# A change to a kernel

A Trainium2 kernel in Tile. Each change is traced through the code before it is run; then its result is given, and at the end why.

## The inputs

From the reference program:

~~~python
kernel_name = 'mk_decoder_preln_d2_seqx_r8_2ca469'
~~~

The reference program's inputs, by name, type and shape:

~~~text
x: float32 [8, 256, 256]
ctx_2048: float32 [8, 64, 256]
mask_BxSx4224_bf0: bool [8, 256, 528]
L0_attn_wq: float32 [256, 256]
L0_attn_bq: float32 [256]
L0_attn_wk: float32 [256, 256]
L0_attn_bk: float32 [256]
L0_attn_wv: float32 [256, 256]
L0_attn_bv: float32 [256]
L0_attn_wo: float32 [256, 256]
L0_attn_bo: float32 [256]
L0_xattn_wq: float32 [256, 256]
L0_xattn_wk: float32 [256, 256]
L0_xattn_wv: float32 [256, 256]
L0_xattn_wo: float32 [256, 256]
L0_ffn_router_weight: float32 [8, 256]
L0_ffn_w_in: float32 [8, 1024, 256]
L0_ffn_w_out: float32 [8, 256, 512]
L0_ffn_bias: float32 [256]
L1_attn_Wq: float32 [16, 256, 16]
L1_attn_bq: float32 [16, 16]
L1_attn_Wk: float32 [4, 256, 16]
L1_attn_bk: float32 [4, 16]
L1_attn_Wv: float32 [4, 256, 16]
L1_attn_bv: float32 [4, 16]
L1_xattn_Wq: float32 [256, 256]
L1_xattn_bq: float32 [256]
L1_xattn_Wkv: float32 [256, 512]
L1_xattn_bkv: float32 [512]
L1_xattn_Wp: float32 [256, 256]
L1_xattn_bp: float32 [256]
L1_ffn_w_router: float32 [256, 16]
L1_ffn_we1: float32 [16, 256, 128]
L1_ffn_we3: float32 [16, 256, 128]
L1_ffn_we2: float32 [16, 128, 256]
L1_ffn_ws1: float32 [256, 512]
L1_ffn_ws3: float32 [256, 512]
L1_ffn_ws2: float32 [512, 256]
~~~

## The kernel

This version passes the check below. Parts that the changes do not touch are left out, as marked.

~~~python
from contextlib import ExitStack
import numpy as np
import concourse.bass as bass
import concourse.tile as tile
from concourse import mybir
from concourse._compat import with_exitstack
from concourse.masks import make_causal_mask, make_identity
F32 = mybir.dt.float32
F32R = mybir.dt.float32r
BF16 = mybir.dt.bfloat16
F16 = mybir.dt.float16
U32 = mybir.dt.uint32
I32 = mybir.dt.int32
# ... lines 14 to 17 left out
AX = mybir.AxisListType
PSUM = bass.MemoryType.PSUM
DRAM = bass.MemoryType.DRAM
P = 128
B, S, D = 8, 256, 256
M = 64
H, HD = 16, 16
GQ = 4
G = 4
GT = B * S // G
NT = GT // P
BG = B // G
KD = D // P
E0, K0, H0 = 8, 2, 512
E1, K1, H1, HS1 = 16, 4, 128, 512
# ... lines 33 to 41 left out
def decoder(ctx: ExitStack, tc: tile.TileContext, t: dict, out: bass.AP):
    nc = tc.nc
    const = ctx.enter_context(tc.tile_pool(name="const", bufs=1))
# ... lines 45 to 47 left out
    small = ctx.enter_context(tc.tile_pool(name="small", bufs=4))
    dram_rows = ctx.enter_context(tc.tile_pool(name="rows", bufs=1, space=DRAM))
# ... lines 50 to 57 left out
    def open_psum(phase, name, same=(), **banks):
        of_tag.clear()
        for tag, bufs in banks.items():
            psum[tag] = phase.enter_context(
                tc.tile_pool(name=f"ps_{tag}_{name}", bufs=bufs, space=PSUM)
            )
        of_tag.update({tag: "mm" for tag in same})
    def in_psum(tag, shape, name, dtype=F32):
# ... lines 66 to 69 left out
    def turned(shape, name, dtype=F32):
# ... lines 71 to 92 left out
    def load_row(name, src):
        row = const.tile([P, src.shape[-1]], F32, tag=name, name=name)
        nc.sync.dma_start(row, src.partition_broadcast(P))
        return row
    def load_cols(name, src):
        cols = const.tile(list(src.shape), F32, tag=name, name=name)
        nc.sync.dma_start(cols, src)
        return cols
    def high(dst, src, scale=1.0, bias=None):
        if bias is not None:
            nc.scalar.activation(dst, src, AF.Identity, bias=bias, scale=float(scale))
        elif scale != 1.0:
            nc.scalar.mul(dst, src, float(scale))
        else:
            nc.scalar.copy(dst, src)
    def low(dst, src, h, scale=1.0, bias=None):
        h = h.bitcast(F32)
        if bias is not None:
            assert scale == 1.0
            nc.vector.scalar_tensor_tensor(dst, src, bias, h, ALU.add, ALU.subtract)
        elif scale != 1.0:
            nc.vector.scalar_tensor_tensor(dst, src, float(scale), h, ALU.mult, ALU.subtract)
        else:
            nc.vector.tensor_tensor(dst, src, h, ALU.subtract)
    def load_split(name, src, scale=1.0):
        n = src.shape[-1]
# ... lines 119 to 133 left out
    ident = const.tile([P, P], F32, tag="ident", name="ident")
# ... lines 135 to 137 left out
    ident4 = const.tile([P, 4, P], BF16, tag="ident4", name="ident4")
    nc.gpsimd.tensor_copy(ident4, ident.unsqueeze(1).to_broadcast([P, 4, P]))
    ident_bf = ident4[:, 0]
    causal4 = const.tile([P, 4, P], BF16, tag="causal4", name="causal4")
    nc.gpsimd.tensor_copy(causal4, causal.unsqueeze(1).to_broadcast([P, 4, P]))
    causal_bf = causal4[:, 0]
    ones = const.tile([P, P], BF16, tag="ones", name="ones")
    nc.vector.memset(ones, 1.0)
    one_row = const.tile([1, P], F32R, tag="one_row", name="one_row")
# ... lines 147 to 154 stand in the diff
    pos_i = const.tile([P, S], I32, tag="pos_i", name="pos_i")
# ... lines 156 to 163 stand in the diff
        ct = pool.tile([P, KD, B * M], F32, tag="ctx_t", name=f"ctx_t_{name}", bufs=1)
        for k in range(KD):
            tp = turned([P, B, M], f"ctx_t_{name}{k}")
            for b in range(B):
                nc.tensor.transpose(tp[:, b, :], kv[:, b, k * P : (k + 1) * P], ident[:M, :M])
# ... lines 169 to 171 left out
    def norm_pairs(first, n_tiles, name, rows=None, on_pool=False, bank="tp"):
        name = f"{name}_{first}"
        g, at = divmod(first, NT)
        xg = xs[g][:, at : at + n_tiles, :]
        stats = small.tile([P, NT, 6], F32, tag="stats", name=f"stats_{name}")
        mv = small.tile([P, NT, 2], F32, tag="mv", name=f"mv_{name}")
# ... lines 178 to 180 left out
        rstd = small.tile([P, NT], F32, tag="rstd", name=f"rstd_{name}")
        some = slice(0, n_tiles)
        with tc.high_priority(offset=SOON):
            nc.gpsimd.tensor_scalar(rstd[:, some], mv[:, some, 1], EPS, None, ALU.add)
            nc.gpsimd.tensor_tensor(rstd[:, some], rstd[:, some], minus_half[:, some], ALU.pow)
            if on_pool:
                shift = small.tile([P, NT], F32, tag="nshift", name=f"nshift_{name}")
                nc.gpsimd.tensor_tensor(shift[:, some], mv[:, some, 0], rstd[:, some], ALU.mult)
                nc.gpsimd.tensor_scalar(shift[:, some], shift[:, some], -1.0, None, ALU.mult)
        for n in range(0, n_tiles, 2):
            if rows is None:
                xn = shared.tile([P, 2, D], F32, tag="xn", name=f"xn_{name}{n}")
            else:
                xn = rows[:, n : n + 2, :D]
            tp = in_psum(bank, [P, KD, 2, P], f"tpx_{name}{n}")
            for i in range(2):
                col = slice(n + i, n + i + 1)
                if on_pool:
                    nc.gpsimd.tensor_scalar(
                        xn[:, i, :], xg[:, n + i, :], rstd[:, col], shift[:, col],
                        ALU.mult, ALU.add,
                    )
                else:
                    nc.vector.tensor_scalar(
                        xn[:, i, :], xg[:, n + i, :], mv[:, col, 0], rstd[:, col],
                        ALU.subtract, ALU.mult,
# ... lines 207 to 209 left out
            yield n, tp.rearrange("p k i q -> p k (i q)")
    def normalised2(first, n_tiles, name, pool, bufs=2, on_pool=False):
        shape = [P, KD, n_tiles * P]
        xh = pool.tile(shape, F32R, tag="xh", name=f"xh_{name}{first}", bufs=bufs)
        xl = pool.tile(shape, F32R, tag="xl", name=f"xl_{name}{first}", bufs=bufs)
        for n, tp in norm_pairs(first, n_tiles, name, None, on_pool):
            cols = slice(n * P, (n + 2) * P)
# ... lines 217 to 244 left out
    STACKED = ((0, 0, 0, 1, 1, 2), (0, 1, 2, 0, 1, 0))
    ALIBI_ROW = 6 * HD
    RING = 3
    def stacked(st, parts, heads, b, which):
        rows = parts.rearrange("c (d h) s -> (c d) h s", h=heads)
        at = 0
        while at < 6:
            first = STACKED[which][at]
# ... lines 253 to 279 left out
    def split_values(work, name, g, x2, w2, row, heads):
# ... lines 281 to 284 left out
        for n in range(0, NT, per):
            ps = product([P, per, n_ch], f"v_{name}{g}{n}")
            for i in range(per):
                project2(ps[:, i], x2, w2, tile_cols(n + i), slice(None))
            f = work.tile([P, per, heads, HD], F32, tag="vf", name=f"vf_{name}{g}{n}", bufs=2)
            nc.vector.tensor_tensor(
                f.rearrange("p n h d -> p n (h d)"), ps,
                row.unsqueeze(1).to_broadcast([P, per, n_ch]), ALU.add,
            )
            for part in range(3):
                dst = v[:, n : n + per, :, part * HD : (part + 1) * HD]
                nc.scalar.copy(dst, f)
                if part < 2:
                    nc.gpsimd.tensor_tensor(f, f, dst, ALU.subtract)
            yield
        return v
    def attention(name, work, ring, top_row, ahead, kv_head, finish, each_slot=None):
# ... lines 302 to 304 left out
        def prepare(g):
            x = yield from ahead(g, qk)
            values[g] = x
        def load(s):
            g, b = divmod(s, BG)
            while g not in qk:
                wanted[0] = max(wanted[0], g)
                next(every)
            scr_q, scr_k, k_heads = qk[g]
            stacked(ring[s % RING][0], scr_q, H, b, 0)
            stacked(ring[s % RING][1], scr_k, k_heads, b, 1)
        def maxima(s, c):
            tag = f"{name}{s}{c}"
            qst, kst = ring[s % RING]
# ... lines 319 to 321 left out
            def head(ps, h, qi, first):
                nc.tensor.matmul(
                    ps, qst[:top_row, h, qi * P : (qi + 1) * P],
                    kst[:top_row, kv_head(h), : (qi + 1) * P], start=first, stop=False,
# ... lines 326 to 330 left out
            nc.vector.tensor_reduce(nm[:, 0, HU * c : HU * (c + 1)], sc, AX.X, ALU.max, negate=True)
            for i in range(2):
                h = HU * c + 2 * i
                sc = bank(f"{tag}b{i}").rearrange("p (h k) -> p h k", k=S)
# ... lines 335 to 341 stand in the diff
            tag = f"{name}{s}"
            nm = nms.pop(s)
            parts = work.tile([P, 2, 2, H], BF16, tag="nmp", name=f"nmp_{tag}", bufs=2)
            nc.vector.tensor_scalar(parts[:, :, 0], nm, LN_UP, None, ALU.add)
            nc.vector.scalar_tensor_tensor(
                parts[:, :, 1], nm, LN_UP, parts[:, :, 0], ALU.add, ALU.subtract
# ... lines 348 to 353 left out
            rows = work.tile([2 * H, 2, P], BF16, tag="nmr", name=f"nmr_{tag}", bufs=2)
            nc.scalar.copy(rows, tp)
            nc.sync.dma_start(
                ring[s % RING][0][top_row : top_row + 2], rows.rearrange("r q t -> r (q t)")
            )
        def weights(s, c):
            tag = f"{name}{s}{c}"
            qst, kst = ring[s % RING]
            e = work.tile([P, 3, 512], F32, tag="e", name=f"e_{tag}", bufs=2)
            def head(ps, h, ki, first):
                nc.tensor.matmul(
                    ps, kst[: top_row + 2, kv_head(h), ki * P : (ki + 1) * P],
                    qst[: top_row + 2, h, ki * P :], start=first, stop=False,
                )
            for i in range(2):
                sc = bank(f"{tag}c{i}")
                view = sc.rearrange("p (h q) -> p h q", q=S)
# ... lines 371 to 382 left out
            nc.vector.tensor_tensor(et[:, 1, :2], e[:, :2], et[:, 0, :2], ALU.subtract)
            nc.gpsimd.tensor_tensor(et[:, 1, 2], e[:, 2], et[:, 0, 2], ALU.subtract)
            ets[s, c] = et
        def outputs(s, c):
# ... lines 387 to 391 left out
            for j in range(HU):
                at = (j % 2) * S
                k0 = et[:, :, j // 2]
                for qi in range(2):
                    terms = [(k0[:, i, at + qi * P : at + (qi + 1) * P], 0) for i in range(2)]
# ... lines 397 to 407 left out
            rz = small.tile([P, 2, HU], F32, tag="rz8", name=f"rz_{tag}")
            nc.vector.reciprocal(rz, a[:, :, :, VP - 1])
            o = os[s][:, :, HU * c : HU * (c + 1), :]
            nc.gpsimd.tensor_tensor(o, a[:, :, :, 0:HD], a[:, :, :, HD : 2 * HD], ALU.add)
            nc.gpsimd.tensor_tensor(o, o, a[:, :, :, 2 * HD : 3 * HD], ALU.add)
# ... lines 413 to 419 stand in the diff
                    yield
                yield from prepare(g)
        every = all_prepared()
        load(0)
        load(1)
        units = [(s, c) for s in range(B) for c in range(NU)]
# ... lines 426 to 429 left out
        for i in range(len(units) + LAG + 3):
            wanted[0] = max(wanted[0], (i + AHEAD) // (BG * NU) + 1)
# ... lines 432 to 439 left out
            if i % NU == LAG % NU and 2 <= (i + NU - LAG % NU) // NU < B:
                load((i + NU - LAG % NU) // NU)
            if u := of(i - LAG - 1):
                outputs(*u)
            if (u := of(i - LAG - 2)) and u[1] == NU - 1:
                o = os.pop(u[0])
# ... lines 446 to 452 stand in the diff
        for k in range(KD):
            nc.tensor.transpose(tp[:, k, :], flat[:, tile_cols(k)], ident)
        ot = [
            shared.tile([P, KD, P], F32R, tag=f"ot{i}", name=f"ot{i}_{name}") for i in range(2)
        ]
        high(ot[0], tp)
        low(ot[1], tp, ot[0])
# ... lines 460 to 487 stand in the diff
                instruction.ins, o.ins.name,
                mybir.DependencyInfo(mybir.DependencyClass.Sync, mybir.DependencyReason.DATA),
                reason="rows in DRAM",
            )
    def scatter(group, members, dst, rows, src, limit):
        r = nc.gpsimd.indirect_dma_start(
# ... lines 494 to 503 stand in the diff
        def __init__(self, m, pool, weights, bufs, each=None, on_pool=False):
            self.m, self.pool, self.weights = m, pool, weights
            self.bufs, self.each, self.on_pool = bufs, each, on_pool
# ... lines 507 to 528 stand in the diff
                for c in range(KD):
                    nc.tensor.matmul(
                        lg[:, n, :], xt[:, c, tile_cols(n)], self.weights[:, c, :],
                        start=(c == 0), stop=(c == KD - 1),
                    )
            logits = small.tile([P, NS, e], F32, tag=f"logits{e}", name=f"logits_{tag}")
            nc.vector.tensor_copy(logits, lg)
            yield
            index = small.tile([P, NS, 8], U32, tag="index", name=f"index_{tag}")
            for n in range(NS):
# ... lines 539 to 553 stand in the diff
            cum = pool.tile([P, NS + 1, e], BF16, tag="cum", name=f"cum_{tag}")
            if self.cum is None:
                nc.vector.memset(cum[:, 0], 0.0)
            else:
                nc.vector.tensor_copy(cum[:, 0], self.cum[:, NS])
            self.cum = cum
            for n in range(NS):
                nc.vector.tensor_tensor(cum[:, n + 1], cum[:, n], sent[:, n], ALU.add)
            yield
            before = in_psum("rt", [P, NS, e], f"before_{tag}")
            flat = before.rearrange("p n e -> p (n e)")
            nc.tensor.matmul(
                flat, earlier, sent.rearrange("p n e -> p (n e)"), start=True, stop=False
            )
            nc.tensor.matmul(
# ... lines 569 to 576 stand in the diff
            )
            slot = pool.tile([P, NS, k], F32, tag="slot", name=f"slot_{tag}")
            nc.vector.tensor_reduce(slot, hot, AX.X, ALU.add)
            slot_i = pool.tile([P, NS, k], I32, tag="slot_i", name=f"slot_i_{tag}")
            nc.vector.tensor_copy(slot_i, slot)
            for n in range(NS):
# ... lines 583 to 589 stand in the diff
                self.each(s, xt)
        def gates(self, scale):
            k, name = self.m.k, self.m.name
            shape = [P, T // P, k]
            w = const.tile(shape, F32, tag=f"w_{name}", name=f"w_{name}")
            nc.vector.tensor_tensor(
                w, self.top[:, :, :k], self.top[:, :, 0:1].to_broadcast(shape), ALU.subtract
            )
            nc.scalar.activation(w, w, AF.Exp)
            z = const.tile([P, T // P, 1], F32, tag=f"z_{name}", name=f"z_{name}")
            nc.vector.tensor_reduce(z.rearrange("p n o -> p (n o)"), w, AX.X, ALU.add)
            nc.vector.reciprocal(z, z)
            if scale != 1.0:
                nc.vector.tensor_scalar(z, z, scale, None, ALU.mult)
            nc.vector.tensor_tensor(w, w, z.to_broadcast(shape), ALU.mult)
            return w
    def steps_of(router, pool):
        m = router.m
# ... lines 608 to 618 stand in the diff
            nc.vector.tensor_copy(until[1][:, :by], until[0][:, :by])
            nc.vector.tensor_tensor(
                until[1][:, by:], until[0][:, by:], until[0][:, : e - by], ALU.add
# ... lines 622 to 661 stand in the diff
            raw = []
            for part in parts:
                r = pool.tile([P, 1024], F32, tag="wraw", name=f"wraw_{tag}_{part.start}", bufs=4)
                nc.sync.dma_start(
                    r[:, : part.stop - part.start],
# ... lines 667 to 679 stand in the diff
                low(w2[1][:, part], r, w2[0][:, part])
            w_in = [a[:, : 2 * KD * n_in].rearrange("p (k n) -> p k n", k=KD) for a in w2]
            w_out = [a[:, 2 * KD * n_in :].rearrange("p (c n) -> p c n", n=D) for a in w2]
            tp = turned([P, KD, 2, P], f"tpx_{tag}")
            for i in range(2):
                for k in range(KD):
                    nc.tensor.transpose(tp[:, k, i, :], xr[:, i, tile_cols(k)], ident)
            x2 = [pool.tile([P, KD, TS], F32R, tag=f"xt{i}", name=f"xt{i}_{tag}", bufs=deep) for i in range(2)]
            flat = tp.rearrange("p k i q -> p k (i q)")
            high(x2[0], flat)
            low(x2[1], flat, x2[0])
            h2 = [pool.tile([P, chunks, TS], F32R, tag=f"ht{i}", name=f"ht{i}_{tag}", bufs=deep) for i in range(2)]
            per = min(2, chunks)
            for c in range(0, chunks, per):
                pair = [psum[a].tile([P, per, TS], F32, tag=a, name=f"{a}_{tag}{c}") for a in ("ha", "hb")]
                for i in range(per):
                    for a in range(2):
                        project2(
                            pair[a][:, i], w_in, x2,
                            slice(a * n_in + (c + i) * P, a * n_in + (c + i + 1) * P), slice(None),
# ... lines 700 to 702 left out
            for i in range(2):
                project2(y[:, i], h2, w_out, tile_cols(i), slice(None), range(chunks))
            ys = pool.tile([P, 2, D], F32, tag="ys", name=f"ys_{tag}", bufs=2)
            at = nc.scalar.copy(ys, y)
            if each_step:
                each_step(s, at)
            for i in range(2):
                scatter(
                    f"from_{m.name}", m.gathered, m.y, to[:, i : i + 1].bitcast(U32),
                    ys[:, i, :], T * m.k,
                )
    def gated2(dst, pair, pool, name):
        shape = list(pair[0].shape)
        sil = pool.tile(shape, F32, tag="sil", name=f"sil_{name}")
        nc.scalar.activation(sil, pair[0], AF.Silu)
        nc.vector.tensor_tensor(sil, sil, pair[1], ALU.mult)
        high(dst[0], sil)
        low(dst[1], sil, dst[0])
    def combine(m, pool, gates, bufs, last=None):
        for s in range(B):
            y = pool.tile([P, NS, m.k, D], F32, tag="rows", name=f"yc_{m.name}{s}", bufs=bufs)
            r = nc.sync.dma_start(
                y.rearrange("p n k d -> p n (k d)"),
                m.y[s * S * m.k : (s + 1) * S * m.k].rearrange("(n p k) d -> p n (k d)", p=P, k=m.k),
            )
            after(r, m.gathered)
            for i in range(NS):
                g, n = divmod(s * NS + i, NT)
                for j in range(m.k):
                    nc.vector.scalar_tensor_tensor(
                        xs[g][:, n, :], y[:, i, j, :], gates[:, s * NS + i, j : j + 1], xs[g][:, n, :],
                        ALU.mult, ALU.add,
                    )
                if last:
                    last(g, n)
    def load_router(name, src, e):
        r = const.tile([P, KD, e], F32, tag=name, name=name)
# ... lines 740 to 742 left out
    r1 = load_router("r1", t["l1_router"], E1)
    shared_rows = dram_rows.tile([B, P, KD * S], F32, tag="shared_x", name="shared_x")
    def shared_x(s, xt):
        nc.sync.dma_start(shared_rows[s], xt.rearrange("p k t -> p (k t)"))
    l0_bq4 = const.tile([P, KD], F32, tag="l0_bq4", name="l0_bq4")
    nc.vector.tensor_scalar(l0_bq4, l0_bq, 0.25, None, ALU.mult)
    def attention_ring(pool, k_heads, top_row):
        ring = []
        for i in range(RING):
            st = []
            for name, heads in (("qst", H), ("kst", k_heads)):
                st.append(pool.tile([P, heads, S], BF16, tag=f"{name}{i}", name=f"{name}{i}", bufs=1))
            nc.gpsimd.dma_start(st[1][top_row : top_row + 2], t["ones"][:, :k_heads])
            ring.append(st)
        return ring
    with ExitStack() as phase:
        pool = phase.enter_context(tc.tile_pool(name="a0", bufs=2))
        open_psum(phase, "a0", sc=4, tp=2, mm=2)
        ring = attention_ring(pool, H, ALIBI_ROW + 6)
        for st in ring:
            for i in range(2):
                nc.gpsimd.dma_start(st[i][ALIBI_ROW : ALIBI_ROW + 6], t["alibi"][i])
        def ahead0(g, qk):
            x2 = normalised2(g * NT, NT, "a0", pool, 1)
            add_row(g, l0_bo)
            yield
            scr_q = yield from split_heads(pool, "a0", g, x2, l0_wq, l0_bq4, KD, P, 1)
            scr_k = yield from split_heads(pool, "a0", g, x2, l0_wk, l0_bk, KD, P, 0)
            qk[g] = scr_q, scr_k, H
            return (yield from split_values(pool, "a0", g, x2, l0_wv, l0_bv, H))
        def finish0(s, qi, o):
            g, n = divmod(2 * s + qi, NT)
# ... lines 775 to 782 stand in the diff
    )
    ctx_parts = [dram_rows.tile([D, B * M], F32, tag=f"ctx{i}", name=f"ctx_part{i}") for i in range(2)]
    with ExitStack() as phase:
        keep = phase.enter_context(tc.tile_pool(name="x0_keep", bufs=1))
        open_psum(phase, "x0", sc=3, tp=2, mm=2, rt=1)
        SK = S + M
        ctx_th, ctx_tl = (
            keep.tile([P, KD, B * M], F32R, tag=f"ctx_t{i}", name=f"ctx_t{i}") for i in "hl"
        )
        ctx_kvs = [keep.tile([M, B, D], F32R, tag=f"ctx_kv{i}", name=f"ctx_kv{i}") for i in range(2)]
        with tc.tile_pool(name="x0_first", bufs=1) as pool:
# ... lines 794 to 801 left out
        router0 = Router(moe0, pool, r0, 2)
        def two_parts(shape, tag, name):
            return [pool.tile(shape, F32R, tag=f"{tag}{i}", name=f"{name}_{i}") for i in range(2)]
        def split2(dst, src, at):
            high(at(dst[0]), src)
            low(at(dst[1]), src, at(dst[0]))
        def ahead_x0(g):
            x2 = normalised2(g * NT, NT, "x0", pool, 2)
            yield
            qt = two_parts([P, KD, GT], "qt", f"qtx{g}")
            kt = two_parts([P, KD, BG, SK], "kt", f"ktx{g}")
            for c in range(KD):
                ps = product([P, GT], f"qx_{g}{c}")
                project2(ps, x_wq, x2, tile_cols(c), slice(None))
                split2(qt, ps, lambda a: a[:, c, :])
                yield
                ps = product([P, BG, S], f"kx_{g}{c}")
                project2(ps, x_wk, x2, tile_cols(c), slice(None))
                split2(kt, ps, lambda a: a[:, c, :, :S])
                for i, src in enumerate((ctx_th, ctx_tl)):
                    nc.gpsimd.tensor_copy(
                        kt[i][:, c, :, S:],
# ... lines 824 to 826 left out
                yield
            v = two_parts([P, NT, D], "vx", f"vx{g}")
            for n in range(NT):
                ps = product([P, D], f"vx_{g}{n}")
                project2(ps, x2, x_wv, tile_cols(n), slice(None))
                split2(v, ps, lambda a: a[:, n, :])
                yield
            return qt, kt, v
        ready, live = {}, {}
        def first(s):
            g, b = divmod(s, BG)
            tag = f"x0{g}{b}"
            qt, kt, _ = ready[g]
            nm = small.tile([P, 2], F32, tag="nm", name=f"nm_{tag}")
            e = pool.tile([P, 2, SK], F32, tag="ex", name=f"e_{tag}")
            z = small.tile([P, 2], F32, tag="z", name=f"z_{tag}")
            for qi in range(2):
                sc = bank(f"{tag}{qi}")[:, :SK]
                q0 = b * S + qi * P
# ... lines 846 to 859 stand in the diff
        def second(s):
            g, b = divmod(s, BG)
            tag = f"x0{g}{b}"
            e, rz = live.pop(s)
            et = two_parts([P, 3, S], "etx", f"et_{tag}")
            for i in range(3):
                rows = P if i < 2 else M
                tp = turned([P, 2, P], f"tp_{tag}{i}")
                for qi in range(2):
                    nc.tensor.transpose(
                        tp[:rows, qi, :], e[:, qi, i * P : i * P + rows], ident
                    )
                split2(et, tp[:rows].rearrange("p q t -> p (q t)"), lambda a: a[:rows, i, :])
            live[s] = et, rz
        def third(s):
# ... lines 875 to 878 left out
            ot = two_parts([P, KD, S], "otx", f"ot_{tag}")
            for c in range(KD):
                av = product([P, S], f"av_{tag}{c}")
# ... lines 882 to 891 left out
            for qi in range(2):
                ps = product([P, D], f"wo_{tag}{qi}")
                project2(ps, ot, x_wo, tile_cols(qi), slice(None))
                n = 2 * b + qi
                nc.vector.scalar_tensor_tensor(
                    xs[g][:, n, :], ps, rz[:, qi : qi + 1], xs[g][:, n, :], ALU.mult, ALU.add
                )
        def all_prepared():
            for g in range(G):
                ready[g] = yield from ahead_x0(g)
        STEPS = 9
        every = all_prepared()
        for _ in range(STEPS + 1):
            next(every)
        todo = []
        for i in range(B + 2):
            if i < B:
                first(i)
            if 0 <= i - 1 < B:
                second(i - 1)
            if 0 <= i - 2 < B:
                third(i - 2)
                todo.append(router0.sequence(i - 2))
            for j in range(5):
                if j + (i + 1) % 2 < 5:
                    advance(every)
                if todo and next(todo[0], todo) is todo:
# ... lines 919 to 922 left out
    warm = const.tile([P, 1], F32, tag="warm", name="warm")
    nc.scalar.activation(warm, minus_half[:, :1], AF.Silu)
    split_pool.close()
    with ExitStack() as phase:
        pool = phase.enter_context(tc.tile_pool(name="f0", bufs=2))
# ... lines 928 to 939 stand in the diff
    l1_wk = load_split("l1_wk", t["l1_wk"])
    l1_wv = load_split("l1_wv", t["l1_wv"])
    l1_bq = load_cols("l1_bq", t["l1_bq"])
    l1_bk = load_cols("l1_bk", t["l1_bk"])
    l1_bv = load_row("l1_bv", t["l1_bv"])
    nc.vector.tensor_scalar(l1_bq, l1_bq, 0.25, None, ALU.mult)
    NM = B * M // P
# ... lines 947 to 954 left out
    def load_row2(name, src, scale=1.0):
        raw = keep.tile([1, D], F32, tag=f"{name}_raw", name=f"{name}_raw")
        nc.sync.dma_start(raw, src.unsqueeze(0))
# ... lines 958 to 969 left out
    scr_k = dram_rows.tile([2 * D, B * M], F32, tag="scr_k", name="scr_k")
    scr_q = {}
    def scale_and_inverse(amax, shape, name):
        s = small.tile(shape, F32, tag="qs", name=f"qs_{name}")
        nc.vector.tensor_scalar(s, amax, 1.0 / 127.0, 1e-8, ALU.mult, ALU.max)
        rs = small.tile(shape, F32, tag="qrs", name=f"qrs_{name}")
        nc.vector.reciprocal(rs, s)
        return s, rs
    def quantised_rows(scr, cols, name, ps_of, sign=1.0):
# ... lines 979 to 981 left out
        amax = small.tile([P, H], F32, tag="amax", name=f"amax_{name}")
        nc.vector.tensor_reduce(amax, yh, AX.X, ALU.max, apply_absolute_value=True)
        s, rs = scale_and_inverse(amax, [P, H], name)
        yield
        nc.gpsimd.tensor_tensor(yh, yh, per_head(rs), ALU.mult)
        nc.vector.tensor_scalar(y, y, ROUND, ROUND, ALU.add, ALU.subtract)
        nc.gpsimd.tensor_tensor(yh, yh, per_head(s), ALU.mult)
        yield
# ... lines 990 to 1006 left out
    def contexts(pool):
# ... lines 1008 to 1018 left out
        for c in range(KD):
# ... lines 1020 to 1034 left out
            nc.vector.tensor_tensor(parts[:, 1, :], yv, parts[:, 0, :], ALU.subtract)
            yield
            for part in range(2):
# ... lines 1038 to 1044 left out
                yield
# ... lines 1046 to 1055 left out
        yield
    attended = [0]
    asked = [0]
    def queries():
        for s in range(B):
            while attended[0] <= s:
                yield
            x2 = normalised2(s * NS, NS, "x1", asks, 1, True)
            for i in range(NS):
                g, n = divmod(s * NS + i, NT)
                nc.gpsimd.tensor_tensor(xs[g][:, n], xs[g][:, n], y_bp, ALU.add)
            yield
            for i in range(NS):
                tn = s * NS + i
                def ps_of(i=i, tn=tn):
                    ps = product([P, D], f"q_{tn}")
                    project2(ps, x2, y_wq, tile_cols(i), slice(None), row=y_bq)
                    return ps
                scr_q[tn] = dram.tile([2 * D, P], F32, tag="scr_xq", name=f"scr_xq{tn}", bufs=16)
                yield from quantised_rows(scr_q[tn], slice(None), f"q{tn}", ps_of)
                asked[0] = tn + 1
    asking = queries()
    with ExitStack() as phase:
        pool = phase.enter_context(tc.tile_pool(name="a1", bufs=2))
        open_psum(phase, "a1", sc=4, tp=2, mm=2)
        ring = attention_ring(pool, GQ, ALIBI_ROW)
        def ahead1(g, qk):
            x2 = normalised2(g * NT, NT, "a1", pool, 1)
            yield
            scr_q = yield from split_heads(pool, "a1", g, x2, l1_wq, l1_bq, KD, P, 1)
            scr_k = yield from split_heads(pool, "a1", g, x2, l1_wk, l1_bk, 1, GQ * HD, 0)
            qk[g] = scr_q, scr_k, GQ
# ... lines 1088 to 1094 stand in the diff
        def finish1(s, qi, o):
            g, n = divmod(2 * s + qi, NT)
            nc.gpsimd.tensor_tensor(
                xs[g][:, n, :], xs[g][:, n, :], o.rearrange("p h d -> p (h d)"), ALU.add
            )
            if qi:
                attended[0] = s + 1
        attention(
            "a1", pool, ring, ALIBI_ROW, ahead1, lambda h: h // (H // GQ), finish1, each_slot
        )
        finish_stream(preparing)
    with ExitStack() as phase:
        pool = phase.enter_context(tc.tile_pool(name="x1", bufs=2))
        open_psum(phase, "x1", same=("tp",), sc=4, mm=2, av=1, rt=1)
        kst = pool.tile([P, H, B * M], F32R, tag="xkst", name="xkst", bufs=1)
# ... lines 1110 to 1114 left out
        for i in range(2):
            tl = pool.tile([P, H, P], F32R, tag=f"xqst{i}", name=f"xqst{i}", bufs=1)
            nc.gpsimd.memset(tl.bitcast(F32), 0.0)
            qsts.append(tl)
        load_stack(kst, scr_k, (0, 1, 0))
        steps16 = []
        for i in range(4):
            tl = pool.tile([P, TH, B * M], F16, tag=f"e16{i}", name=f"e16{i}", bufs=1)
            nc.vector.memset(tl.bitcast(F32), TWO_1024)
            steps16.append(tl)
        router1 = Router(moe1, pool, r1, 2, shared_x, True)
        loaded = [0]
        def load_queries(tn):
            while asked[0] <= tn:
                next(asking)
# ... lines 1130 to 1133 left out
        def weights_of(hi):
            tn, h = divmod(hi, H)
            chunk, j = divmod(hi, TH)
            while loaded[0] < min(tn + 2, T // P):
                load_queries(loaded[0])
                loaded[0] += 1
            sc = psum["sc"].tile([P, B * M], F32, tag="sc", name=f"sc_x1{hi}")
# ... lines 1141 to 1186 left out
        def finish3(tn):
# ... lines 1188 to 1191 left out
            s, last = divmod(tn, NS)
# ... lines 1193 to 1213 left out
    with ExitStack() as phase:
# ... lines 1215 to 1217 left out
        for name, src in (("ws1", t["l1_ws1"]), ("ws3", t["l1_ws3"]), ("ws2", t["l1_ws2"])):
# ... lines 1219 to 1264 left out
        combine(
            moe1, pool, gates1, 3,
            last=lambda g, n: nc.sync.dma_start(out_tok[g][:, n], xs[g][:, n]),
# ... lines 1268 to 1280 left out
def _alibi():
    start = 2.0 ** (-8.0 / H)
    left = np.array([start * start**h for h in range(H)], np.float32)
    ones, place = np.ones((H, S), np.float32), np.tile(np.arange(S, dtype=np.float32), (H, 1))
    slope = []
    for _ in range(3):
# ... lines 1287 to 1352 left out
~~~

## The check

Each version is built for the chip and then run in the instruction-level simulator with its race detector on. The run must end, and the outputs must be finite and agree with the reference within bounds. A version can fail by a data race, a semaphore race, a deadlock, NaN or inf, wrong values, a read of memory that it has not written, or a refusal by the build. The simulator fills memory that was never written with NaN and refuses most reads of bytes that still belong to an earlier tile. Tile gives a tile its slot at its first write; tiles of one tag take their slots in the order in which the code first writes them, while other ready work may be reordered; a deadlock over slots is found when the kernel is built. The race detector takes semaphore waits and drains, with what follows from them, as order. Queue order serves between TensorE's matmuls and transposes, except in the row-tile case below; on another engine it does not order a compute instruction's write after an earlier compute instruction's read, whatever the distance. It also counts as data races, when nothing orders them, two engines on one PSUM bank and 32-partition quadrant, reads included; two matmuls from different row tiles of one tiling mode into one bank and quadrant; and two Pool instructions in which different Q7 cores both read or both write the same 16 partitions, the cores being counted from each operand's start partition. A wait on an engine's compute instruction covers its earlier compute instructions. Most reads of SBUF or PSUM bytes last written under another tensor's name are refused, padding included.

## Change 1, to the kernel above

~~~diff
--- before.py
+++ after.py
@@ -147,8 +147,8 @@
     nc.vector.memset(one_row.bitcast(F32), 1.0)
     earlier = const.tile([P, P], BF16, tag="earlier", name="earlier")
     nc.vector.tensor_scalar(earlier, causal, MASKED / 2, None, ALU.is_le)
-    blank = const.tile([P, 2, D + 4], F32, tag="blank", name="blank")
-    nc.vector.memset(blank.bitcast(I32), 1 << 20)
+    blank = const.tile([P, 2, D + 2 * K1], F32, tag="blank", name="blank")
+    nc.vector.memset(blank[:, :, D:], 64.0)
     nc.gpsimd.memset(blank[:, :, :D], 0.0)
     minus_half = const.tile([P, NT], F32, tag="minus_half", name="minus_half")
     nc.gpsimd.memset(minus_half, -0.5)
@@ -156,8 +156,6 @@
     nc.gpsimd.iota(pos_i, pattern=[[1, S]], base=0, channel_multiplier=0)
     pos = const.tile([P, S], F32, tag="pos", name="pos")
     nc.vector.tensor_copy(pos, pos_i)
-    region = const.tile([P, E1], F32, tag="region", name="region")
-    nc.vector.tensor_scalar(region, pos[:, :E1], float(B * S), None, ALU.mult)
     def load_context(pool, name):
         kv = pool.tile([M, B, D], F32, tag="ctx_kv", name=f"ctx_kv_{name}", bufs=1)
         nc.sync.dma_start(kv, t["ctx"].rearrange("b m d -> m b d"))
@@ -335,7 +333,7 @@
                 for j in range(2):
                     head(sc[:, j], h + j, 1, j == 0)
                 nc.tensor.matmul(sc[:, :, P:], ident_bf, causal4[:, :2], start=False, stop=True)
-                last[0] = nc.vector.tensor_reduce(
+                nc.vector.tensor_reduce(
                     nm[:, 1, h : h + 2], sc, AX.X, ALU.max, negate=True
                 )
         def shift(s):
@@ -413,7 +411,7 @@
             nc.gpsimd.tensor_tensor(
                 o, o, rz.unsqueeze(3).to_broadcast([P, 2, HU, HD]), ALU.mult
             )
-        wanted, last = [0], [None]
+        wanted = [0]
         def all_prepared():
             for g in range(G):
                 while wanted[0] < g:
@@ -446,7 +444,7 @@
                 for qi in range(2):
                     finish(u[0], qi, o[:, qi])
             if each_slot:
-                each_slot(last[0])
+                each_slot()
     def turned_parts(name, o):
         flat = o.rearrange("p h d -> p (h d)")
         tp = turned([P, KD, P], f"tpo_{name}")
@@ -460,28 +458,23 @@
         return ot
     T = B * S
     TS = 2 * P
-    RW = D + 4
+    PLACE = 2.0**-22
     class Moe:
         def __init__(self, name, experts, k):
             self.name, self.experts, self.k = name, experts, k
             self.steps = (T * k + experts * (TS - 1)) // TS
-            spare = (self.steps - T * k // TS) * TS
-            self.rows = -(-(experts * T + spare) // 512) * 512
-            self.x = dram_rows.tile([self.rows, RW], F32, tag=f"x_{name}", name=f"x_{name}")
+            self.region = T + TS
+            self.width = D + 2 * k
+            self.rows = experts * self.region + TS
+            self.x = dram_rows.tile([self.rows, self.width], F32, tag=f"x_{name}", name=f"x_{name}")
             self.y = dram_rows.tile([T * k, D], F32, tag=f"y_{name}", name=f"y_{name}")
-            self.blank = []
-            self.stream = self.fill()
             self.scattered = []
             self.gathered = []
-        def fill(self):
-            flat = self.x.rearrange("(n p r i) w -> n p r (i w)", p=P, r=2, i=2)
-            src = blank.rearrange("p i w -> p (i w)").unsqueeze(1).to_broadcast([P, 2, 2 * RW])
-            for n in range(self.rows // 512):
-                yield nc.sync.dma_start(flat[n], src)
-    def fill(m, pieces, since):
-        for _ in range(pieces):
-            if r := next(m.stream, None):
-                after(r, [since])
+            self.blank(slice(experts * self.region, self.rows))
+        def blank(self, rows):
+            return nc.sync.dma_start(
+                self.x[rows, :].rearrange("(p i) w -> p i w", p=P), blank[:, :, : self.width]
+            )
     def after(instruction, others):
         for o in others:
             tc.add_manual_dep(
@@ -494,10 +487,11 @@
             out=dst, out_offset=bass.IndirectOffsetOnAxis(ap=rows, axis=0),
             in_=src, in_offset=None, bounds_check=limit - 1, oob_is_err=False,
         )
+        disjoint(group, r)
+        members.append(r)
+    def disjoint(group, r):
         tc.declare_no_dep(r.ins, group=group, reason="each row has one writer")
         tc.add_to_no_dep_group(group, r.ins)
-        members.append(r)
-        return r
     moe0, moe1 = Moe("f0", E0, K0), Moe("f1", E1, K1)
     NS = S // P
     class Router:
@@ -507,22 +501,19 @@
             self.top = const.tile([P, T // P, 8], F32, tag="top", name=f"top_{m.name}")
             self.cum = None
             k = m.k
-            self.dest = pool.tile(
-                [P, T // P, k], I32, tag=f"dest_{m.name}", name=f"dest_{m.name}", bufs=1
-            )
-            nc.gpsimd.iota(
-                self.dest, pattern=[[P * k, T // P], [-1, k]], base=k - 1, channel_multiplier=k
-            )
+            shape = [P, T // P, k]
+            dest = pool.tile(shape, I32, tag="dest_i", name=f"dest_i_{m.name}", bufs=1)
+            nc.gpsimd.iota(dest, pattern=[[P * k, T // P], [1, k]], base=0, channel_multiplier=k)
+            self.dest = pool.tile(shape, F32, tag="dest", name=f"dest_{m.name}", bufs=1)
+            nc.vector.tensor_scalar(self.dest, dest, PLACE, None, ALU.mult)
         def sequence(self, s):
             m, pool = self.m, self.pool
             e, k, tag = m.experts, m.k, f"{m.name}_{s}"
-            rows = pool.tile([P, NS, RW], F32, tag="rows", name=f"rows_{tag}", bufs=self.bufs)
+            rows = pool.tile([P, NS, m.width], F32, tag="rows", name=f"rows_{tag}", bufs=self.bufs)
             xt = pool.tile([P, KD, S], F32, tag="rxt", name=f"rxt_{tag}", bufs=1)
             for _, tp in norm_pairs(s * NS, NS, f"r{m.name}", rows, self.on_pool, "rt"):
                 nc.scalar.copy(xt, tp)
-            nc.gpsimd.tensor_copy(
-                rows[:, :, D : D + k].bitcast(I32), self.dest[:, s * NS : (s + 1) * NS]
-            )
+            nc.gpsimd.tensor_copy(rows[:, :, D + k :], self.dest[:, s * NS : (s + 1) * NS])
             yield
             lg = in_psum("rt", [P, NS, e], f"r_{tag}")
             for n in range(NS):
@@ -539,15 +530,14 @@
                 top = self.top[:, s * NS + n, :]
                 nc.vector.max(top, logits[:, n, :])
                 nc.vector.max_index(index[:, n, :], top, logits[:, n, :])
-            at = small.tile([P, NS, k], F32, tag=f"at{k}", name=f"at_{tag}")
+            at = rows[:, :, D : D + k]
             nc.vector.tensor_copy(at, index[:, :, :k])
             hot = pool.tile([P, NS, k, e], F32, tag="hot", name=f"hot_{tag}")
-            shape = [P, NS * k, e]
-            nc.vector.tensor_tensor(
-                hot.rearrange("p n k e -> p (n k) e"),
-                pos[:, :e].unsqueeze(1).to_broadcast(shape),
-                at.rearrange("p n k -> p (n k)").unsqueeze(2).to_broadcast(shape), ALU.is_equal,
-            )
+            for n in range(NS):
+                nc.vector.tensor_tensor(
+                    hot[:, n], pos[:, :e].unsqueeze(1).to_broadcast([P, k, e]),
+                    at[:, n].unsqueeze(2).to_broadcast([P, k, e]), ALU.is_equal,
+                )
             sent = pool.tile([P, NS, e], BF16, tag="sent", name=f"sent_{tag}")
             with nc.allow_low_precision("small whole numbers"):
                 nc.vector.tensor_reduce(sent, hot.rearrange("p n k e -> p n e k"), AX.X, ALU.add)
@@ -569,8 +559,9 @@
                 flat, ones, cum[:, :NS].rearrange("p n e -> p (n e)"), start=False, stop=True
             )
             place = pool.tile([P, NS, e], F32, tag="place", name=f"place_{tag}")
-            nc.vector.tensor_tensor(
-                place, before, region[:, :e].unsqueeze(1).to_broadcast([P, NS, e]), ALU.add
+            nc.vector.scalar_tensor_tensor(
+                place, pos[:, :e].unsqueeze(1).to_broadcast([P, NS, e]), float(m.region), before,
+                ALU.mult, ALU.add,
             )
             nc.vector.tensor_tensor(
                 hot, hot, place.unsqueeze(2).to_broadcast([P, NS, k, e]), ALU.mult
@@ -583,7 +574,7 @@
                 for j in range(k):
                     scatter(
                         f"to_{m.name}", m.scattered, m.x,
-                        slot_i[:, n, j : j + 1].bitcast(U32), rows[:, n, : D + k - j], m.rows,
+                        slot_i[:, n, j : j + 1].bitcast(U32), rows[:, n], m.rows,
                     )
                     yield
             if self.each:
@@ -608,11 +599,17 @@
         e, n = m.experts, m.steps
         total = in_psum("rt", [P, e], f"total_{m.name}")
         nc.tensor.matmul(total, ones, router.cum[:, NS], start=True, stop=True)
-        full = pool.tile([1, e], F32, tag="full", name=f"full_{m.name}", bufs=1)
-        nc.vector.tensor_scalar(full, total[:1], TS / 2 - 0.5, 1.0 / TS, ALU.add, ALU.mult)
+        table = const.tile([P, 3, n], I32, tag=f"table_{m.name}", name=f"table_{m.name}")
+        ends = pool.tile([P, e], F32, tag="ends", name=f"ends_{m.name}", bufs=1)
+        nc.vector.scalar_tensor_tensor(
+            ends, pos[:, :e], float(m.region), total, ALU.mult, ALU.add
+        )
+        nc.vector.tensor_copy(table[:, 2, :e], ends)
+        full = pool.tile([P, e], F32, tag="full", name=f"full_{m.name}", bufs=1)
+        nc.vector.tensor_scalar(full, total, TS / 2 - 0.5, 1.0 / TS, ALU.add, ALU.mult)
         nc.vector.tensor_scalar(full, full, ROUND, ROUND, ALU.add, ALU.subtract)
-        nc.vector.tensor_scalar(full[:, 0:1], full[:, 0:1], 1.0, None, ALU.max)
-        until = [pool.tile([1, e], F32, tag=f"until{i}", name=f"until{i}_{m.name}", bufs=1) for i in range(2)]
+        nc.vector.tensor_scalar(full, full, 1.0, None, ALU.max)
+        until = [pool.tile([P, e], F32, tag=f"until{i}", name=f"until{i}_{m.name}", bufs=1) for i in range(2)]
         nc.vector.tensor_copy(until[0], full)
         by = 1
         while by < e:
@@ -622,40 +619,47 @@
             )
             until.reverse()
             by *= 2
-        past = pool.tile([1, n, e], F32, tag="past", name=f"past_{m.name}", bufs=1)
-        shape = [1, n, e]
+        past = pool.tile([P, n, e], F32, tag="past", name=f"past_{m.name}", bufs=1)
+        shape = [P, n, e]
         nc.vector.tensor_tensor(
             past, until[0].unsqueeze(1).to_broadcast(shape),
-            pos[:1, :n].unsqueeze(2).to_broadcast(shape), ALU.is_le,
+            pos[:, :n].unsqueeze(2).to_broadcast(shape), ALU.is_le,
         )
-        which = pool.tile([1, n], F32, tag="which", name=f"which_{m.name}", bufs=1)
+        which = const.tile([P, n], F32, tag=f"which_{m.name}", name=f"which_{m.name}")
         nc.vector.tensor_reduce(which, past, AX.X, ALU.add)
         nc.vector.tensor_tensor(past, past, full.unsqueeze(1).to_broadcast(shape), ALU.mult)
-        first = pool.tile([1, n], F32, tag="first", name=f"first_{m.name}", bufs=1)
+        first = pool.tile([P, n], F32, tag="first", name=f"first_{m.name}", bufs=1)
         nc.vector.tensor_reduce(first, past, AX.X, ALU.add)
-        nc.vector.tensor_tensor(first, pos[:1, :n], first, ALU.subtract)
+        nc.vector.tensor_tensor(first, pos[:, :n], first, ALU.subtract)
         nc.vector.tensor_scalar(first, first, float(TS), None, ALU.mult)
-        nc.vector.scalar_tensor_tensor(first, which, float(T), first, ALU.mult, ALU.add)
-        table = const.tile([1, 2, n], I32, tag=f"table_{m.name}", name=f"table_{m.name}")
+        nc.vector.scalar_tensor_tensor(first, which, float(m.region), first, ALU.mult, ALU.add)
+        nc.vector.tensor_scalar(first, first, float(e * m.region), None, ALU.min)
         nc.vector.tensor_scalar(which, which, float(e - 1), None, ALU.min)
         nc.vector.tensor_copy(table[:, 0], which)
         nc.vector.tensor_copy(table[:, 1], first)
-        return table
+        return table, which
     def experts(m, pool, table, weights, chunks, deep, each_step=None):
         cols = weights.shape[-1]
         n_in = chunks * P
+        table, expert = table
+        blanks = []
+        def loaded(i, at, most):
+            return nc.values_load(
+                table[0:1, i, at : at + 1], engines=[mybir.EngineType.SP], min_val=0,
+                max_val=most, skip_runtime_bounds_check_because="worked out within these bounds",
+            )
+        def blank_after(e):
+            blanks.append(m.blank(bass.ds(loaded(2, e, m.rows - TS), TS)))
+            disjoint(f"to_{m.name}", blanks[-1])
+        for e in range(3):
+            blank_after(e)
         for s in range(m.steps):
             tag = f"{m.name}s{s}"
             if s:
-                which, first = (
-                    nc.values_load(
-                        table[0:1, i, s : s + 1], engines=[mybir.EngineType.SP], min_val=0,
-                        max_val=(m.experts - 1, m.rows - TS)[i],
-                        skip_runtime_bounds_check_because="worked out within these bounds",
-                    )
-                    for i in range(2)
-                )
-                which, first = bass.ds(which, 1), bass.ds(first, TS)
+                which = bass.ds(loaded(0, s, m.experts - 1), 1)
+                first = bass.ds(loaded(1, s, m.rows - TS), TS)
+                if s + 2 < m.experts:
+                    blank_after(s + 2)
             else:
                 which, first = slice(0, 1), slice(0, TS)
             parts = [slice(c, min(c + 1024, cols)) for c in range(0, cols, 1024)]
@@ -667,13 +671,20 @@
                     weights[which].rearrange("o p n -> (o p) n")[:, part],
                 )
                 raw.append(r[:, : part.stop - part.start])
-            xr = pool.tile([P, 2, RW], F32, tag="xr", name=f"xr_{tag}", bufs=3)
+            xr = pool.tile([P, 2, m.width], F32, tag="xr", name=f"xr_{tag}", bufs=3)
             after(
                 nc.sync.dma_start(xr, m.x[first, :].rearrange("(i p) w -> p i w", p=P)),
-                m.scattered,
+                m.scattered + blanks[: s + 1],
             )
             to = pool.tile([P, 2], I32, tag="to", name=f"to_{tag}", bufs=6)
-            nc.vector.tensor_reduce(to, xr[:, :, D:].bitcast(I32), AX.X, ALU.min)
+            near = pool.tile([P, 2, m.k], F32, tag="near", name=f"near_{tag}")
+            nc.vector.scalar_tensor_tensor(
+                near, xr[:, :, D : D + m.k], expert[:, s : s + 1], xr[:, :, D + m.k :],
+                ALU.not_equal, ALU.add,
+            )
+            nearest = pool.tile([P, 2], F32, tag="nearest", name=f"nearest_{tag}")
+            nc.vector.tensor_reduce(nearest, near, AX.X, ALU.min)
+            nc.vector.tensor_scalar(to, nearest, 1.0 / PLACE, None, ALU.mult)
             w2 = [pool.tile([P, cols], F32R, tag=f"w{i}", name=f"w{i}_{tag}", bufs=deep) for i in range(2)]
             for r, part in zip(raw, parts):
                 high(w2[0][:, part], r)
@@ -775,8 +786,7 @@
             ps = product([P, D], f"wo0_{s}{qi}")
             project2(ps, turned_parts(f"a0{s}{qi}", o), l0_wo, slice(None), slice(None))
             nc.vector.tensor_tensor(xs[g][:, n, :], ps, xs[g][:, n, :], ALU.add)
-        attention("a0", pool, ring, ALIBI_ROW + 6, ahead0, lambda h: h, finish0, lambda at: fill(moe0, 1, at))
-        assert next(moe0.stream, None) is None
+        attention("a0", pool, ring, ALIBI_ROW + 6, ahead0, lambda h: h, finish0)
     x_wq, x_wk, x_wv, x_wo = (
         load_split(f"l0x_{n}", t[f"l0x_{n}"], 1.0 / 16 if n == "wq" else 1.0)
         for n in ("wq", "wk", "wv", "wo")
@@ -846,14 +856,13 @@
                 project2(
                     sc, qt, [k[:, :, b, :] for k in kt], slice(q0, q0 + P), slice(None)
                 )
-                at = nc.vector.tensor_reduce(
+                nc.vector.tensor_reduce(
                     nm[:, qi : qi + 1], sc, AX.X, ALU.max, negate=True
                 )
                 nc.scalar.activation(
                     e[:, qi, :], sc, AF.Exp,
                     bias=nm[:, qi : qi + 1], accum_out=z[:, qi : qi + 1],
                 )
-            fill(moe1, 4, at)
             rz = small.tile([P, 2], F32, tag="rz2", name=f"rz_{tag}")
             nc.vector.reciprocal(rz, z)
             live[s] = e, rz
@@ -928,12 +937,10 @@
         open_psum(phase, "f0", tp=2, mm=2, ha=2, hb=2)
         bias0 = load_row("bias0", t["l0_ffn_bias"])
         def each_step(s, at):
-            fill(moe1, 2, at)
             if s < T // P:
                 g, n = divmod(s, NT)
                 after(nc.gpsimd.tensor_tensor(xs[g][:, n], xs[g][:, n], bias0, ALU.add), [at])
         experts(moe0, pool, table0, t["l0_w"], H0 // P, 2, each_step)
-        assert next(moe1.stream, None) is None
         combine(moe0, pool, router0.gates(1.0), 4)
     open_split("1", 14)
     l1_wq = load_split("l1_wq", t["l1_wq"], 0.25)
@@ -1088,7 +1095,7 @@
             return (yield from split_values(pool, "a1", g, x2, l1_wv, l1_bv, GQ))
         first = phase.enter_context(tc.tile_pool(name="x1_first", bufs=1))
         preparing = contexts(first)
-        def each_slot(at):
+        def each_slot():
             advance(preparing)
             if asked[0] < 2 * NS:
                 advance(asking)
~~~

### Trace

1. Hunks in order.
 - `blank`: [P,2,264], columns 256.. set to 64.0.
 - `region` tile removed.
 - `attention`: `last` removed; `each_slot()` takes no argument.
 - `Moe`: region 2304 rows per expert, width D+2k, `fill` stream replaced by `blank(rows)`, tail of 256 rows blanked at construction.
 - `disjoint` split out of `scatter`, which no longer returns.
 - Router: `dest` becomes F32 scaled by 2^-22; rows hold k expert ids, then k destinations.
 - `place` uses `m.region`; scatters send whole rows.
 - `steps_of`: all P partitions, a third table row `ends`, every expert at least one step.
 - `experts`: dynamic blanks per expert; `to` worked out from `near`, `nearest`.
 - Calls of `fill` and their asserts removed.

2. Which waits and writers go with `fill`? It wrote all of `m.x` before the scatters, so every row was defined. Now only scattered rows, 256 rows after each expert's last, and the tail are written. Every window read must fall in those rows; steps 3 to 5 test this.

3. Row coverage within a region. Expert e with count c has rows e·2304 to e·2304+c−1, from `place = pos*m.region + before`. Its steps number max(1, ceil(c/256)), so the windows end at c+255 at most, or at 256 for c=0. `ends = pos*region + total` gives e·2304+c, and the blank covers 256 rows from there. c ≤ 2048, so the blank stops at 2304, the next region's start. The c=0 window is exactly the blank. Rounding: total 1 gives 128.5/256 → 1; 256 gives 1.498 → 1; 257 gives 1.502 → 2; 0 gives 0.498 → 0, lifted by the max.

4. Step count. With every expert at least 1, does the sum fit `steps`? For m empty experts of 8: at most m + floor(16 + (8−m)·255/256) = m+16+8−m−1 = 23, and (4096+2040)//256 = 23. For 16 experts the same sum gives 47, and 12272//256 = 47. So all tokens are served.

5. Surplus steps. `which` is e before its clamp, so `first` = e·2304 + a nonnegative number, cut by `float(e * m.region)` to 18432 for moe0. That is `rows - TS` (18688−256), the tail blanked by `__init__`. Bounds hold for `loaded` too: the largest `ends` is 7·2304+2048 = 18176. Is the tail ordered before its read? It is outside the no-dep group, scatters name the whole `m.x`, so they follow it, and reads carry `m.scattered`.

6. Are blanks issued and awaited in time? Before step 0, blanks 0, 1, 2. Step 1 adds 3; step 5 adds 7; later steps of moe0 add none. Since each expert takes a step, step s reads an expert of index at most s, and the read waits for `blanks[: s + 1]`. Step 0 uses rows 0..255 and expert 0, as `until[0]` ≥ 1 makes `which[0]` zero. For moe1, step 13 adds blank 15, needed at step 15 at the earliest.

7. Can a blank race? Blank and scatters share `disjoint`'s group, so no tracked edge joins them. Addresses: scatters stop at e·2304+c−1, the blank starts at e·2304+c. Reads of earlier steps stay in lower experts' windows or in the same expert after its blank. `rearrange("(p i) w -> p i w")` walks the 256 rows once each. Nothing overlaps, so no order is needed except blank before its own window, supplied in step 6. SP issues blanks before the read that awaits them, so no cycle arises.

8. Is every byte of a scattered row written? For moe1 the row is 264 wide: `xn = rows[:, n : n + 2, :D]` fills 0..255, `at = rows[:, :, D : D + k]` 256..259, the Pool copy 260..263. For moe0 the last two pieces are two columns each. The scatter's source `rows[:, n]` matches `m.width`. The source of a blank is `blank[:, :, : self.width]`, defined by both memsets up to 264.

9. Decoding. `dest` is token·k+j, iota pattern [1,k] with base 0, matching `y`'s "(n p k)" and the gates' j. Largest 8191·2^-22. In `near`, the matching entry is 0+dest; another is 1+dest, exact because fp32 spacing at 1 is 2^-23. The min picks the match, and multiplying by 2^22 returns the integer exactly. A blank gives 1+64 = 65, times 4194304 = 272629760, below 2^31 and above `T * m.k - 1`, so `oob_is_err=False` drops it. How the simulator forms an address for a skipped index is not printed; the bound test precedes any use that is visible. The Trainium skill does not say.

10. Operands. `near` takes `expert[:, s:s+1]`, an F32 [P,1] pointer scalar: `which` is now a const [P,n], written on all partitions from `total`, whose matmul with `ones` fills 128 rows. It is clamped after `first` uses it and before `experts`. `place` and `ends` each have one PSUM tensor input, which the Trainium skill's PSUM page allows. int32 inputs are converted to fp32 and stay far under 2^24. `table[:, 2, :e]` fits since e ≤ n; its remaining columns are never loaded.

11. `hot` in two instructions: `hot[:, n]` is [P,k,e], compared with `at[:, n]`; both n are covered. `at` is written by Vector before that, and Tile orders it.

12. Names. Inside `Moe.blank` the word `blank` resolves to the enclosing tile, since class scope is not searched. `experts` unpacks `table, expert` from the pair `steps_of` returns; the moe1 call is not printed. `RW`, `region` and `last[0]` have no printed use left. The a0 call passes no `each_slot`; `each_step(s, at)` keeps its use of `at`.

13. Space. `blank` +32 B, `rows` and `xr` of moe1 +32 B per slot, `near` and `nearest` small, `dest_i` 256 B, table and which a few hundred bytes; `region` and `at` go. Growth is under 1 KiB; the total cannot be formed.

14. Registers on SP: one extra load per expert, consumed by one blank. The allocator's limit is not printed; before, two loads per step were live likewise.

15. Weighing: no fault on any schedule followed. Riskiest access is the read of window rows past the count, closed by `m.scattered + blanks[: s + 1]` with `full` at least 1. Remaining doubt lies in the treatment of unordered dynamic blanks against scatters, and in left-out space. The forecast is a pass.

Verdict before the run: it passes the check (chance of passing: 80 in 100).

### Result

The version passed the check.

## Why change 1 passed

A near version produced NaN or inf:

~~~text
NonfiniteError: x_f0_146 has 644 nan elements, 0.967548076923077%
~~~

From that version to this one (the hunks that bear on the fault; 6 others are left out):

~~~diff
--- before.py
+++ after.py
@@ -465,6 +465,7 @@
             self.steps = (T * k + experts * (TS - 1)) // TS
             self.region = T + TS
+            self.width = D + 2 * k
             self.rows = experts * self.region + TS
-            self.x = dram_rows.tile([self.rows, RW], F32, tag=f"x_{name}", name=f"x_{name}")
+            self.x = dram_rows.tile([self.rows, self.width], F32, tag=f"x_{name}", name=f"x_{name}")
             self.y = dram_rows.tile([T * k, D], F32, tag=f"y_{name}", name=f"y_{name}")
             self.scattered = []
@@ -502,20 +502,17 @@
             self.cum = None
             k = m.k
-            self.dest = pool.tile(
-                [P, T // P, k], I32, tag=f"dest_{m.name}", name=f"dest_{m.name}", bufs=1
-            )
-            nc.gpsimd.iota(
-                self.dest, pattern=[[P * k, T // P], [-1, k]], base=k - 1, channel_multiplier=k
-            )
+            shape = [P, T // P, k]
+            dest = pool.tile(shape, I32, tag="dest_i", name=f"dest_i_{m.name}", bufs=1)
+            nc.gpsimd.iota(dest, pattern=[[P * k, T // P], [1, k]], base=0, channel_multiplier=k)
+            self.dest = pool.tile(shape, F32, tag="dest", name=f"dest_{m.name}", bufs=1)
+            nc.vector.tensor_scalar(self.dest, dest, PLACE, None, ALU.mult)
         def sequence(self, s):
             m, pool = self.m, self.pool
             e, k, tag = m.experts, m.k, f"{m.name}_{s}"
-            rows = pool.tile([P, NS, RW], F32, tag="rows", name=f"rows_{tag}", bufs=self.bufs)
+            rows = pool.tile([P, NS, m.width], F32, tag="rows", name=f"rows_{tag}", bufs=self.bufs)
             xt = pool.tile([P, KD, S], F32, tag="rxt", name=f"rxt_{tag}", bufs=1)
             for _, tp in norm_pairs(s * NS, NS, f"r{m.name}", rows, self.on_pool, "rt"):
                 nc.scalar.copy(xt, tp)
-            nc.gpsimd.tensor_copy(
-                rows[:, :, D : D + k].bitcast(I32), self.dest[:, s * NS : (s + 1) * NS]
-            )
+            nc.gpsimd.tensor_copy(rows[:, :, D + k :], self.dest[:, s * NS : (s + 1) * NS])
             yield
             lg = in_psum("rt", [P, NS, e], f"r_{tag}")
@@ -534,13 +531,12 @@
                 nc.vector.max(top, logits[:, n, :])
                 nc.vector.max_index(index[:, n, :], top, logits[:, n, :])
-            at = small.tile([P, NS, k], F32, tag=f"at{k}", name=f"at_{tag}")
+            at = rows[:, :, D : D + k]
             nc.vector.tensor_copy(at, index[:, :, :k])
             hot = pool.tile([P, NS, k, e], F32, tag="hot", name=f"hot_{tag}")
-            shape = [P, NS * k, e]
-            nc.vector.tensor_tensor(
-                hot.rearrange("p n k e -> p (n k) e"),
-                pos[:, :e].unsqueeze(1).to_broadcast(shape),
-                at.rearrange("p n k -> p (n k)").unsqueeze(2).to_broadcast(shape), ALU.is_equal,
-            )
+            for n in range(NS):
+                nc.vector.tensor_tensor(
+                    hot[:, n], pos[:, :e].unsqueeze(1).to_broadcast([P, k, e]),
+                    at[:, n].unsqueeze(2).to_broadcast([P, k, e]), ALU.is_equal,
+                )
             sent = pool.tile([P, NS, e], BF16, tag="sent", name=f"sent_{tag}")
             with nc.allow_low_precision("small whole numbers"):
@@ -579,5 +575,5 @@
                     scatter(
                         f"to_{m.name}", m.scattered, m.x,
-                        slot_i[:, n, j : j + 1].bitcast(U32), rows[:, n, : D + k - j], m.rows,
+                        slot_i[:, n, j : j + 1].bitcast(U32), rows[:, n], m.rows,
                     )
                     yield
@@ -675,5 +672,5 @@
                 )
                 raw.append(r[:, : part.stop - part.start])
-            xr = pool.tile([P, 2, RW], F32, tag="xr", name=f"xr_{tag}", bufs=3)
+            xr = pool.tile([P, 2, m.width], F32, tag="xr", name=f"xr_{tag}", bufs=3)
             after(
                 nc.sync.dma_start(xr, m.x[first, :].rearrange("(i p) w -> p i w", p=P)),
@@ -681,5 +678,12 @@
             )
             to = pool.tile([P, 2], I32, tag="to", name=f"to_{tag}", bufs=6)
-            nc.vector.tensor_reduce(to, xr[:, :, D:].bitcast(I32), AX.X, ALU.min)
+            near = pool.tile([P, 2, m.k], F32, tag="near", name=f"near_{tag}")
+            nc.vector.scalar_tensor_tensor(
+                near, xr[:, :, D : D + m.k], expert[:, s : s + 1], xr[:, :, D + m.k :],
+                ALU.not_equal, ALU.add,
+            )
+            nearest = pool.tile([P, 2], F32, tag="nearest", name=f"nearest_{tag}")
+            nc.vector.tensor_reduce(nearest, near, AX.X, ALU.min)
+            nc.vector.tensor_scalar(to, nearest, 1.0 / PLACE, None, ALU.mult)
             w2 = [pool.tile([P, cols], F32R, tag=f"w{i}", name=f"w{i}_{tag}", bufs=deep) for i in range(2)]
             for r, part in zip(raw, parts):
~~~

The easiest place to break was the tail of a scattered row. The starting kernel's `fill` wrote every row of `m.x` before the scatters, so a scatter of `rows[:, n, : D + k - j]` could leave its last columns to the fill's `1 << 20`. With `fill` gone, `blank` writes only the 256 rows after each expert's last one and the 256 at the end; an occupied row gets nothing but its scatter.

The near version kept the short source and rows of `D + 4` = 260. For moe0, k = 2, so j = 0 wrote 258 columns and left 2, and j = 1 wrote 257 and left 3. The message fits: 644 is 0.9675% of 66560 = 256 × 260, one window's read. If all 256 rows were occupied, 124 × 2 + 132 × 3 = 644; that split is likely, since the message does not give it.

The passing version sends `rows[:, n]`, of width `D + 2 * k`, with `:D`, `D : D + k` and `D + k :` all written first, so each occupied row is complete. `near` and its `min` then choose the destination, with no need for untouched filler. The deciding rule, that the simulator fills memory that was never written with NaN, comes from the stated check.

The trace in hindsight. The forecast was right. Step 8 decided it: the row pieces 256..259 and 260..263 leave no byte of a scattered row unwritten, which is the gap the near version fell into. Steps 3 to 6 cover the rows past the count, and their totals of 23 and 47 steps recount correctly. Step 15 called the rows past the count the riskiest; the near run failed in a read of 260-wide rows whose NaN count fits the occupied ones. Steps 12, 13 and 14 leaned on unprinted lines (the moe1 call, the space total, the register limit) and step 9 on an unseen treatment of skipped indices; the pass settles these for the check, and nothing was run on a chip.

To carry over. When a fill of a whole buffer is replaced by blanks of selected rows, check that each remaining writer covers the full width its readers load, columns as well as rows.
